# A change to a kernel

A Trainium2 kernel in raw Bass. Each change is traced through the code before it is run; then its result is given, and at the end why.

## The inputs

From the reference program:

~~~python
kernel_name = 'mk_cond_resid_d4_seqx_r2_62f061'
~~~

The reference program's inputs, by name, type and shape:

~~~text
x: float32 [2, 2048, 512]
cond_1024: float32 [2, 512]
L0_cond_Wx: float32 [512, 512]
L0_cond_Wh: float32 [512, 512]
L0_cond_b: float32 [512]
L2_cond_W_ih: float32 [512, 512]
L2_cond_W_hh: float32 [512, 512]
L2_cond_b_ih: float32 [512]
L2_cond_b_hh: float32 [512]
L3_cond_Wz: float32 [1024, 512]
L3_cond_bz: float32 [512]
L3_cond_Wr: float32 [1024, 512]
L3_cond_br: float32 [512]
L3_cond_Wh: float32 [1024, 512]
L3_cond_bh: float32 [512]
L3_cond_Wp: float32 [512, 512]
L3_cond_bp: float32 [512]
~~~

## The kernel

This version passes the check below. Parts that the changes do not touch are left out, as marked.

~~~python
import concourse.bass as bass
from concourse import mybir
from contextlib import ExitStack
B, T, D = 2, 2048, 512
P = 128
QUAD = 32
NJ = P // QUAD
KT = D // P
STEPS = QUAD // B
# ... lines 10 to 16 stand in the diff
GATE_PIECES = ((0, PROP), (PROP, HALF), (HALF, STEPS))
KH = KT // 2
W = P // 2
PARTS = 3
SPLIT_OPS = (2 * PARTS - 1) * KT
def cond_resid_kernel(nc, xT, condT, w_rnn_x, w_rnn_h, b_rnn, w_ih, w_hh, b_ih, b_hh,
                      w_rc_x, w_z_x, w_r_h, w_z_h, w_c_h, b_rcz, w_p, b_p, rnn_spill, gates_spill, out):
# ... lines 24 to 27 left out
    with ctx:
        def sb(name, *free, dtype=fp32):
            return ctx.enter_context(nc.sbuf_tensor(name, [P, *free], dtype))[:]
        def sem(name):
            return ctx.enter_context(nc.semaphore(name))
        def piece_sems(name):
            return [sem(name + "_low"), sem(name + "_high")]
        rnn_x = sb("rnn_x", KT, D)
        rnn_h = sb("rnn_h", KT, NJ, P)
        rnn_h_parts = sb("rnn_h_parts", KT, NJ, PARTS, P, dtype=bf16)
        z_h_parts = sb("z_h_parts", KT, NJ, PARTS, P, dtype=bf16)
        ih = sb("ih", KT, D)
        hh = sb("hh", KT, D)
        rcz_x = sb("rcz_x", KT, NJ, 3 * P)
        r_h = sb("r_h", KT, D)
        z_h = sb("z_h", KT, NJ, P)
        c_h = sb("c_h", KT, D)
# ... lines 45 to 52 stand in the diff
        zeros = sb("zeros", QUAD)
        cond = sb("cond", KT, B)
        ones = sb("ones", QUAD)
        x_next = sb("x_next", KT, ROWS)
        x_mid = sb("x_mid", KT, ROWS)
        rnn_hist = sb("rnn_hist", KT, ROWS)
        rnn_rows = sb("rnn_rows", P)
        gates_rows = sb("gates_rows", 3, P)
        rnn_seeds = sb("rnn_seeds", STEPS, P)
        gates_seeds = sb("gates_seeds", STEPS, 3, P)
        x1 = sb("x1", KT, ROWS)
        qx = sb("qx", KT, ROWS)
        qx_half = sb("qx_half", 2, ROWS)
        qx_sum = sb("qx_sum", ROWS)
        logit = sb("logit", ROWS)
        top = sb("top", STEPS)
        shifted = sb("shifted", ROWS)
        expd = sb("expd", ROWS)
        denom = sb("denom", STEPS)
        inv = sb("inv", STEPS)
        weight = sb("weight", ROWS)
        weight1 = sb("weight1", ROWS)
        x2 = sb("x2", KT, ROWS)
        mid_T = sb("mid_T", KT, ROWS)
# ... lines 77 to 82 stand in the diff
        h_term_T = sb("h_term_T", KT, QUAD)
        l_state, l_pre = sb("l_state", KT, PARTS, B), sb("l_pre", KT, B)
        l_T, z_T = sb("l_T", KT, QUAD), sb("z_T", KT, QUAD)
        r_tanh, z_tanh = sb("r_tanh", KT, B), sb("z_tanh", KT, B)
        z_pre = sb("z_pre", KT, B)
# ... lines 88 to 92 left out
        def part(h, q, k=slice(0, KT)):
            k0, k1 = (k.start, k.stop) if isinstance(k, slice) else (k, k + 1)
            first = B * SCAN * k0 + SCAN - 1 + q
            words = h[:, first:first + B * SCAN * (k1 - k0) - SCAN + 1:SCAN]
            return words.rearrange("p (k b) -> p k b", b=B) if isinstance(k, slice) else words
# ... lines 98 to 109 left out
        ps_z, ps_l, ps_mid, ps_p = (bank(n) for n in ("ps_z", "ps_l", "ps_mid", "ps_p"))
# ... lines 111 to 115 left out
        logits_at, rnn_in_at = slice(0, ROWS), slice(3 * P, 4 * P)
        loaded_rnn, loaded_ih, loaded_gru = sem("loaded_rnn"), sem("loaded_ih"), sem("loaded_gru")
        x_next_loaded, x_mid_loaded, stored = sem("x_next_loaded"), sem("x_mid_loaded"), sem("stored")
        banks_clear, banks_open, ones_set, states_set = sem("banks_clear"), sem("banks_open"), sem("ones_set"), sem("states_set")
        h_term_product, h_term_T_done = sem("h_term_product"), sem("h_term_T_done")
        h_term_a_done, h_term_ready = sem("h_term_a_done"), sem("h_term_ready")
        l_seeded, l_product, l_T_done, l_pre_done, l_tanh_done = (
            sem(n) for n in ("l_seeded", "l_product", "l_T_done", "l_pre_done", "l_tanh_done"))
        l_state_done, l_rest_done, l_ready = sem("l_state_done"), sem("l_rest_done"), sem("l_ready")
        cond_split, rnn_weight_parts = sem("cond_split"), sem("rnn_weight_parts")
        c_weights_halved = sem("c_weights_halved")
        loaded_z, z_weight_parts = sem("loaded_z"), sem("z_weight_parts")
        h_rest_done, h_parts_ready, z_pre_done = sem("h_rest_done"), sem("h_parts_ready"), sem("z_pre_done")
        r_seeded, r_product = sem("r_seeded"), piece_sems("r_product")
        r_T_done, r_tanh_done = piece_sems("r_T_done"), piece_sems("r_tanh_done")
        z_seeded, z_product, z_T_done, z_tanh_done = (sem(n) for n in ("z_seeded", "z_product", "z_T_done", "z_tanh_done"))
        c_seeded, c_product = sem("c_seeded"), piece_sems("c_product")
        c_T_done = piece_sems("c_T_done")
        c_and_kept_done, c_tanh_high_done = sem("c_and_kept_done"), sem("c_tanh_high_done")
        rh_ready = piece_sems("rh_ready")
        state_ready, h_pre_ready = piece_sems("state_ready"), piece_sems("h_pre_ready")
        p_seeded, p_product, p_T_done = sem("p_seeded"), sem("p_product"), sem("p_T_done")
        x1_done, qx_done, qx_half_done, qx_sum_done = (sem(n) for n in ("x1_done", "qx_done", "qx_half_done", "qx_sum_done"))
        logit_product, logit_done, top_done, shifted_done = (sem(n) for n in ("logit_product", "logit_done", "top_done", "shifted_done"))
# ... lines 140 to 148 stand in the diff
        gates_fetched = [sem("gates_fetched_%d" % first) for first, _ in GATE_PIECES]
        y_ready, x3_ready = sem("y_ready"), sem("x3_ready")
        def after(engine, semaphore, count):
            if not isinstance(count, int) or count > 0:
                engine.wait_ge(semaphore, count)
        def running(i):
# ... lines 155 to 160 stand in the diff
            return not isinstance(i, int) or LAG <= i + 1 < CHUNKS + LAG
        def group(i, u):
            return GROUPS * (i - LAG) + u // PROP + 1
        def scanned(i, t, u):
            if u % PROP == PROP - 1:
                return h_pre, h_pre_ready, group(i, u)
            return h_odd if u % 2 else h_even, state_ready, t + AHEAD + 1
        def entering(u):
            return h_even if u % 2 else h_odd
        def rnn_behind(i, u):
            return not isinstance(i, int) or 0 < STEPS * i + u <= STEPS * CHUNKS
        def last_step(i, u):
            return isinstance(i, int) and i == CHUNKS + LAG - 1 and u == STEPS - 1
        def rnn_runs(i, u):
            return not isinstance(i, int) or STEPS * i + u < STEPS * CHUNKS
        def all_iterations(engine, iteration):
            for i in range(LAG + 1):
                iteration(i)
            with nc.Fori(LAG + 1, CHUNKS - 2, engines=[engine.engine], hint_back_edge=engine.engine == mybir.EngineType.DVE) as i:
                iteration(i)
            for i in range(CHUNKS - 2, CHUNKS + LAG):
# ... lines 182 to 185 left out
        def _(sp):
            sp.dma_start(x_next[:, :, :], xT[0, :, :, :]).then_inc(x_next_loaded, 16)
            for tile, dram in ((rnn_x, w_rnn_x), (bias_rnn, b_rnn), (cond, condT), (rnn_h.rearrange("p k j n -> p k (j n)"), w_rnn_h)):
                sp.dma_start(tile, dram).then_inc(loaded_rnn, 16)
            sp.dma_start(x_mid[:, :, :], xT[0, :, :, :]).then_inc(x_mid_loaded, 16)
            for tile, dram in ((hh, w_hh), (bias_ih, b_ih), (bias_hh, b_hh), (ih, w_ih)):
                sp.dma_start(tile, dram).then_inc(loaded_ih, 16)
            def spill_rnn(chunk):
                sp.wait_ge(rnn_rows_done, chunk + 1)
                for half in range(2):
                    after(sp, rnn_fetched[half], 16 * B * chunk)
# ... lines 197 to 214 stand in the diff
                                     gates_spill.rearrange("(j t b) g n -> j t b g n", j=NJ, b=B)[:, steps, b, gates, :])\
# ... lines 216 to 222 stand in the diff
            sp.dma_start(z_h.rearrange("p k j n -> p k (j n)"), w_z_h).then_inc(loaded_z, 16)
            for tile, dram in ((rcz_x[:, :, :, 0:2 * P], w_rc_x), (rcz_x[:, :, :, 2 * P:3 * P], w_z_x.rearrange("p k (j n) -> p k j n", j=NJ)), (bias_rcz, b_rcz), (bias_p, b_p), (r_h, w_r_h), (c_h, w_c_h), (prop_w, w_p)):
# ... lines 225 to 253 stand in the diff
            all_iterations(sp, iteration)
            sp.wait_ge(stored, 16 * CHUNKS)
        @block.gpsimd
        def _(pool):
            tt = nc.gpsimd.tensor_tensor
            nc.gpsimd.memset(ones[:, :], 1.0).then_inc(ones_set, 1)
# ... lines 260 to 265 stand in the diff
            tt(h_term_a[:, :, :], h_term_T[:, :, 0:B], bias_hh[:, :].unsqueeze(2).to_broadcast([P, KT, B]), ALU.add).then_inc(h_term_a_done, 1)
            pool.wait_ge(h_term_a_done, 1)
            tt(h_term[:, :, :], h_term_a[:, :, :], bias_ih[:, :].unsqueeze(2).to_broadcast([P, KT, B]), ALU.add).then_inc(h_term_ready, 1)
            pool.wait_ge(h_term_ready, 1)
            for k in range(KT):
                last = tt(h_rep[:, k, :].rearrange("p (t b) -> p t b", b=B), zeros[:, :].rearrange("p (t b) -> p t b", b=B),
                          h_term[:, k, :].unsqueeze(1).to_broadcast([P, STEPS, B]), ALU.add)
            last.then_inc(h_rep_ready, 1)
            def output(i, u):
                t = STEPS * (i - LAG) + u
# ... lines 276 to 278 left out
                tt(y[:, :, rows], x3[:, :, rows], part(h, 0), ALU.add).then_inc(y_ready, 1)
            def split(i, u):
                t = STEPS * i + u
                pool.wait_ge(l_state_done, t + 1)
                tt(l_state[:, :, 1, :], l_state[:, :, 0, :], top_halves(l_state[:, :, 0, :]), ALU.subtract).then_inc(l_rest_done, 1)
# ... lines 284 to 286 left out
                tt(l_state[:, :, 2, :], l_state[:, :, 1, :], top_halves(l_state[:, :, 1, :]), ALU.subtract).then_inc(l_ready, 1)
            def by_step(tile):
                return tile.rearrange("p (t b) -> p t b", b=B)
            def iteration(i):
                rnn, mid, gru, proj = running(i)
                if gru:
                    after(pool, stored, 16 * (i - LAG))
                for u in range(STEPS):
                    if gru and u > 0:
                        output(i, u - 1)
                    if mid and u == 5:
                        pool.wait_ge(expd_done, i)
                        tt(denom[:, :], by_step(expd[:, :])[:, :, 0], by_step(expd[:, :])[:, :, 1], ALU.add).then_inc(denom_done, 1)
                    if rnn_behind(i, u):
                        split(i, u - 1)
                    if mid and u == 0:
                        pool.wait_ge(l_tanh_done, STEPS * i)
                        pool.wait_ge(x_mid_loaded, 16 * i)
                        tt(x1[:, :, :], x_mid[:, :, :], rnn_hist[:, :, :], ALU.add).then_inc(x1_done, 1)
                    if mid and u == 1:
                        pool.wait_ge(x1_done, i)
                        for k in range(KT):
                            last = tt(by_step(qx[:, k, :]), by_step(x1[:, k, :]), cond[:, k, :].unsqueeze(1).to_broadcast([P, STEPS, B]), ALU.mult)
                        last.then_inc(qx_done, 1)
                    if mid and u == 2:
                        pool.wait_ge(qx_done, i)
                        tt(qx_half[:, :, :], qx[:, 0:2, :], qx[:, 2:4, :], ALU.add).then_inc(qx_half_done, 1)
                        pool.wait_ge(qx_half_done, i)
                        tt(qx_sum[:, :], qx_half[:, 0, :], qx_half[:, 1, :], ALU.add).then_inc(qx_sum_done, 1)
                    if mid and u == 4:
                        pool.wait_ge(top_done, i)
                        tt(by_step(shifted[:, :]), by_step(logit[:, :]), top[:, :].unsqueeze(2).to_broadcast([P, STEPS, B]),
                           ALU.subtract).then_inc(shifted_done, 1)
                    if mid and u == 5:
                        pool.wait_ge(inv_done, i)
                        tt(by_step(weight[:, :]), by_step(expd[:, :]), inv[:, :].unsqueeze(2).to_broadcast([P, STEPS, B]),
                           ALU.mult).then_inc(weight_done, 1)
                        pool.wait_ge(weight_done, i)
                        tt(weight1[:, :], weight[:, :], ones[:, :], ALU.add).then_inc(weight1_done, 1)
                        pool.wait_ge(weight1_done, i)
                        tt(x2[:, :, :], x1[:, :, :], weight1[:, :].unsqueeze(1).to_broadcast([P, KT, ROWS]), ALU.mult).then_inc(x2_done, 1)
                    if mid and u == 9:
                        pool.wait_ge(mid_tanh_done, i)
                        tt(x3_new[:, :, :], x2[:, :, :], mid_tanh[:, :, :], ALU.add).then_inc(x3_new_done, 1)
# ... lines 331 to 339 stand in the diff
            def product(psum, rows, stationary, weights, width=P, seeded=False):
                for k in range(KT):
                    for j in range(NJ):
                        last = nc.tensor.matmul(psum[QUAD * j:QUAD * j + rows, 0:width], stationary(k), weights(k, j),
                                                start=(k == 0 and not seeded), stop=(k == KT - 1), skip_group_check=seeded)
                return last
            def seeded_product(psum, stationary, w, tiles):
                for k in tiles:
                    for j in range(NJ):
                        last = nc.tensor.matmul(psum[QUAD * j:QUAD * j + B, 0:P], stationary(k), w[:, k, P * j:P * (j + 1)],
                                                start=False, stop=(k == KT - 1), skip_group_check=True)
                return last
            def product_in_parts(psum, state_parts, w_parts, tiles=range(KT)):
                for k in tiles:
                    for q in range(PARTS):
                        for j in range(NJ):
                            last = nc.tensor.matmul(psum[QUAD * j:QUAD * j + PARTS * B, 0:P], state_parts(k), w_parts[:, k, j, q, :],
                                                    start=False, stop=(k == KT - 1 and q == PARTS - 1), skip_group_check=True)
                return last
            def halved_product(pair, at, stationary, w, ready, count, done, early=((0, 0), (0, 1), (1, 0))):
                def piece(k, n):
                    for j in range(NJ):
                        last = nc.tensor.matmul(pair[QUAD * j:QUAD * j + B, n, at:at + W], stationary(k), w[:, k, P * j + W * n:P * j + W * (n + 1)],
                                                start=False, stop=(k == KT - 1), skip_group_check=True)
                    return last
                pe.wait_ge(ready[0], count)
                for k, n in early:
                    piece(k, n)
                pe.wait_ge(ready[1], count)
                for n in range(2):
                    for k in range(KT):
                        if (k, n) not in early:
                            last = piece(k, n)
                    last.then_inc(done[n], 1)
            def open_bank(psum):
                for j in range(NJ):
                    last = nc.tensor.matmul(psum[QUAD * j:QUAD * (j + 1), 0:P], zeros[:, :], rnn_x[:, 0, 0:P], start=True, stop=True)
# ... lines 377 to 407 stand in the diff
                pe.wait_ge(mid_seeded, i)
                product(ps_mid, ROWS, lambda k: x2[:, k, :], columns(ih), seeded=True).then_inc(mid_product, 1)
# ... lines 410 to 416 stand in the diff
                if gru:
                    h = entering(u)
                    halved_product(ps_r, R_AT, lambda k: part(h, 0, k), r_h, state_ready, t, r_product)
                    pe.wait_ge(h_parts_ready, t)
                    product_in_parts(ps_z, lambda k: state_columns(h, k), z_h_parts).then_inc(z_product, 1)
                    halved_product(ps_c, C_AT, lambda k: rh[:, k, :], c_h, rh_ready, t, c_product)
                if rnn:
                    if not gru:
                        pe.wait_ge(l_seeded, t + 1)
                    after(pe, l_ready, t)
                    state = lambda k: rows_of(top_halves(l_state[:, k, :, :]))
                    product_in_parts(ps_l, state, rnn_h_parts, range(0, 1))
                    if advance is not None:
                        advance()
                    product_in_parts(ps_l, state, rnn_h_parts, range(1, KT)).then_inc(l_product, 1)
                elif advance is not None:
                    advance()
            def propagation(g):
                for n, k in enumerate(PIECES):
                    pe.wait_ge(h_pre_ready[n], g)
                    last = seeded_product(ps_p, lambda k: part(h_pre, 0, k), prop_w, range(k.start, k.stop))
                last.then_inc(p_product, 1)
            for i in range(LAG):
                if i == 1:
                    pe.wait_ge(loaded_gru, 16 * 7)
                for u in range(STEPS):
# ... lines 443 to 464 stand in the diff
                pe.reg_add(even, even, 2)
                pe.reg_add(odd, odd, 2)
            def pair_of_steps(rnn):
                step(rnn, True, even, 0)
                step(rnn, True, odd, 1, two_steps_on)
            def next_group():
# ... lines 471 to 477 stand in the diff
                    return "chunks_" + name + "_" + part
                def arm(part):
                    return nc.body(label(part), valid_engines=[pe.engine])
                pe.addr_align(256, offset=0, max_nops=0)
                pe.br(label("pair"))
                with arm("pair"):
                    pair_of_steps(rnn)
                    pe.br_lt(even, stop, on_true=label("pair"), on_false=label("group"))
                with arm("group"):
                    propagation(groups)
                    pe.br_lt(even, after_mid, on_true=label("early"), on_false=label("late"))
# ... lines 489 to 495 stand in the diff
                    project_mid(chunk)
                    next_group()
                    pe.br(label("pair"))
                with arm("late"):
                    pe.br_lt(even, after_gates, on_true=label("gates"), on_false=label("last"))
                with arm("gates"):
                    project_gates(chunk)
# ... lines 503 to 510 stand in the diff
                nc.switch_bb(label("done"))
            def last_chunk():
                pe.br("tail_pair")
                with nc.body("tail_pair", valid_engines=[pe.engine]):
                    pair_of_steps(False)
                    pe.br_lt(even, stop, on_true="tail_pair", on_false="tail_group")
                with nc.body("tail_group", valid_engines=[pe.engine]):
                    propagation(groups)
                    next_group()
                    pe.br_lt(even, STEPS * (CHUNKS + LAG) - PROP, on_true="tail_pair", on_false="tail_end")
# ... lines 521 to 527 stand in the diff
        @block.vector
        def _(dve):
            tt = nc.vector.tensor_tensor
            for psum in (ps_r[:, 0, :], ps_r[:, 1, :], ps_z, ps_c[:, 0, :], ps_c[:, 1, :], ps_l, ps_mid, ps_p):
                last = nc.vector.memset(psum[:, :], 0.0)
            last.then_inc(banks_clear, 1)
# ... lines 534 to 537 left out
            for n, k in enumerate(((0, KH), (KH, KT))):
                nc.vector.memset(rh[:, k[0]:k[1], :], 0.0).then_inc(rh_ready[n], AHEAD - 1)
            for h in (h_even, h_odd):
                last = nc.vector.memset(part(h, 2), 0.0)
            last.then_inc(h_parts_ready, AHEAD - 1)
# ... lines 543 to 545 left out
            def transpose_piece(n, product, pair, at, pieces, T_done, count):
                dve.wait_ge(product[n], count)
                nc.vector.transpose(pieces[n].rearrange("p k r -> p (k r)"), pair[:, n, at:at + W]).then_inc(T_done[n], 1)
            def flat(tile):
                return tile.rearrange("p k r -> p (k r)")
            def rnn_input_rows(chunk):
                dve.wait_ge(rnn_in_product, chunk + 1)
                after(dve, rnn_spilled, 16 * chunk)
                tt(rnn_rows[:, :], ps_mid[:, rnn_in_at], bias_rnn[:, :], ALU.add).then_inc(rnn_rows_done, 1)
            dve.wait_ge(loaded_rnn, 16 * 4)
            rnn_input_rows(0)
            for n, k in enumerate(PIECES):
                nc.vector.tensor_copy(part(h_odd, 0, k), cond[:, k, :]).then_inc(state_ready[n], AHEAD)
            nc.vector.tensor_copy(l_state[:, :, 0, :], cond[:, :, :]).then_inc(cond_split, 1)
            dve.wait_ge(cond_split, 1)
            tt(l_state[:, :, 1, :], l_state[:, :, 0, :], top_halves(l_state[:, :, 0, :]), ALU.subtract).then_inc(cond_split, 1)
            dve.wait_ge(cond_split, 2)
            tt(l_state[:, :, 2, :], l_state[:, :, 1, :], top_halves(l_state[:, :, 1, :]), ALU.subtract).then_inc(states_set, 1)
            def split_weights(w, w_parts, done, ops):
                for n in ops:
                    stage, k = n // KT, n % KT
                    after(dve, done, n - KT + 1)
                    if stage % 2 == 0:
                        nc.vector.tensor_copy(w_parts[:, k, :, stage // 2, :], w[:, k, :, :]).then_inc(done, 1)
                    else:
                        tt(w[:, k, :, :], w[:, k, :, :], w_parts[:, k, :, stage // 2, :], ALU.subtract).then_inc(done, 1)
# ... lines 572 to 578 stand in the diff
                transposed(flat(l_T[:, :, :]), ps_l).then_inc(l_T_done, 1)
            def summed_parts(tile, rows):
                return nc.vector.tensor_reduce(tile[:, :, :], rows, mybir.AxisListType.X, ALU.add)
            def rnn_pre(i, u):
                dve.wait_ge(l_T_done, STEPS * i + u + 1)
                summed_parts(l_pre, l_T[:, :, 0:PARTS * B].rearrange("p k (q b) -> p k b q", b=B)).then_inc(l_pre_done, 1)
            def split_state(i, u):
                t = STEPS * (i - LAG) + u
                h = entering(u)
                dve.wait_ge(state_ready[1], t + AHEAD)
                after(dve, y_ready, t - 1)
                tt(part(h, 1), part(h, 0), part_top(h, 0), ALU.subtract).then_inc(h_rest_done, 1)
# ... lines 591 to 593 left out
                tt(part(h, 2), part(h, 1), part_top(h, 1), ALU.subtract).then_inc(h_parts_ready, 1)
            def iteration(i):
                rnn, mid, gru, proj = running(i)
                for u in range(STEPS):
                    t = STEPS * (i - LAG) + u
                    if gru:
                        split_state(i, u)
                    if rnn_behind(i, u) and not gru:
                        rnn_T(i, u - 1)
                        rnn_pre(i, u - 1)
                    if gru:
                        transpose_piece(0, r_product, ps_r, R_AT, r_T, r_T_done, t + 1)
                        if rnn_behind(i, u):
                            rnn_pre(i, u - 1)
                        transpose_piece(1, r_product, ps_r, R_AT, r_T, r_T_done, t + 1)
                        for n, k in enumerate(PIECES):
                            dve.wait_ge(r_tanh_done[n], t + 1)
                            nc.vector.scalar_tensor_tensor(rh[:, k, :], r_tanh[:, k, :], 1.0, part(entering(u), 0, k), ALU.add, ALU.mult).then_inc(rh_ready[n], 1)
                        dve.wait_ge(z_product, t + 1)
                        transposed(flat(z_T[:, :, :]), ps_z).then_inc(z_T_done, 1)
# ... lines 614 to 620 stand in the diff
                        dve.wait_ge(mid_product, i)
                        transposed(flat(mid_T[:, :, :]), ps_mid).then_inc(mid_T_done, 1)
                    if mid and u == 4:
                        dve.wait_ge(logit_done, i)
                        pair = logit[:, :].rearrange("p (t b) -> p t b", b=B)
                        tt(top[:, :], pair[:, :, 0], pair[:, :, 1], ALU.max).then_inc(top_done, 1)
                    if mid and u == 5:
                        dve.wait_ge(denom_done, i)
                        nc.vector.reciprocal(inv[:, :], denom[:, :]).then_inc(inv_done, 1)
                    if gru:
                        transpose_piece(0, c_product, ps_c, C_AT, c_T, c_T_done, t + 1)
                        dve.wait_ge(z_tanh_done, t + 1)
                        nc.vector.scalar_tensor_tensor(scan_add[:, :, :, 1], z_tanh[:, :, :], 1.0, part(entering(u), 0), ALU.add, ALU.mult).then_inc(c_and_kept_done, 1)
                        transpose_piece(1, c_product, ps_c, C_AT, c_T, c_T_done, t + 1)
                        h, ready, _ = scanned(i, t, u)
                        for n, k in enumerate(PIECES):
# ... lines 637 to 640 left out
                            nc.vector.tensor_tensor_scan(scan_row(h, k),
                                                         scan_mul[:, k, :, :].rearrange("p k b s -> p (k b s)"),
                                                         scan_add[:, k, :, :].rearrange("p k b s -> p (k b s)"),
                                                         0.0, ALU.mult, ALU.add).then_inc(ready[n], 1)
# ... lines 645 to 656 left out
        def _(act):
            def seed(psum, rows):
                return nc.scalar.activation(psum[:, 0:P], rows, ACT.Copy)
            def seed_pair(pair, at, rows):
                return nc.scalar.activation(pair[:, :, at:at + W], rows.rearrange("p (h n) -> p h n", h=2), ACT.Copy)
            def seed_rnn(i, u):
# ... lines 663 to 665 left out
                seed(ps_l, rnn_seeds[:, u, :]).then_inc(l_seeded, 1)
            def seed_gate(i, u, gate, psum, T_done, seeded):
                for piece, (first, _) in enumerate(GATE_PIECES):
                    if u == first:
                        act.wait_ge(gates_fetched[piece], 16 * 2 * B * (i - LAG + 1))
                after(act, T_done, STEPS * (i - LAG) + u)
                if gate == 2:
                    seed(psum, gates_seeds[:, u, gate, :]).then_inc(seeded, 1)
                else:
                    seed_pair(psum, R_AT if gate == 0 else C_AT, gates_seeds[:, u, gate, :]).then_inc(seeded, 1)
            def seed_next_gate(i, u, gate, psum, T_done, seeded):
                if u < STEPS - 1:
                    seed_gate(i, u + 1, gate, psum, T_done, seeded)
                elif next_gru(i):
                    seed_gate(i + 1, 0, gate, psum, T_done, seeded)
            def rnn_state(i, u):
                act.wait_ge(l_pre_done, STEPS * i + u + 1)
                nc.scalar.activation(l_state[:, :, 0, :], l_pre[:, :, :], ACT.Tanh).then_inc(l_state_done, 1)
            def rnn_tanh(i, u):
# ... lines 685 to 691 stand in the diff
                for u in range(STEPS):
                    t = STEPS * (i - LAG) + u
                    if rnn_behind(i, u) and not gru:
                        rnn_state(i, u - 1)
# ... lines 696 to 715 stand in the diff
                    if mid and u == 10:
                        if isinstance(i, int) and i == 1:
                            act.wait_ge(loaded_gru, 16 * 7)
                        nc.scalar.activation(ps_mid[:, 0:3 * P], bias_rcz[:, :, :].rearrange("p g n -> p (g n)"), ACT.Copy).then_inc(gates_in_seeded, 1)
# ... lines 720 to 726 stand in the diff
                            nc.scalar.activation(r_tanh[:, k, :], r_T[n][:, :, 0:B], ACT.Tanh, scale=0.5).then_inc(r_tanh_done[n], 1)
                            if rnn_behind(i, u):
                                if n == 0:
                                    rnn_state(i, u - 1)
                                else:
                                    rnn_tanh(i, u - 1)
                        if rnn:
                            seed_rnn(i, u)
                    if gru:
# ... lines 736 to 738 left out
                        nc.scalar.activation(z_tanh[:, :, :], z_pre[:, :, :], ACT.Tanh, scale=-0.5).then_inc(z_tanh_done, 1)
                        act.wait_ge(z_tanh_done, t + 1)
                        nc.scalar.activation(scan_mul[:, :, :, 1], z_tanh[:, :, :], ACT.Copy, bias=1.0, scale=-1.0)
# ... lines 742 to 749 left out
                    if u % PROP == PROP - 1:
                        if gru and not last_step(i, u):
# ... lines 752 to 755 left out
                            seed(ps_p, bias_p[:, :]).then_inc(p_seeded, 1)
                            seed_next_gate(i, u, 1, ps_c, c_T_done[1], c_seeded)
                if isinstance(i, int) and i == LAG - 1:
                    act.wait_ge(loaded_gru, 16 * 7)
                    seed(ps_p, bias_p[:, :]).then_inc(p_seeded, 1)
# ... lines 761 to 774 left out
        return np.ascontiguousarray(np.repeat(b.reshape(NJ, P), QUAD, axis=0))
# ... lines 776 to 792 left out
    args.append(nc.dram_tensor("gates_spill", (P, 3, P), mybir.dt.float32, kind="Internal").ap())
# ... lines 794 to 798 left out
~~~

## The check

Each version is built for the chip and then run in the instruction-level simulator with its race detector on. The run must end, and the outputs must be finite and agree with the reference within bounds. A version can fail by a data race, a semaphore race, a deadlock, NaN or inf, wrong values, a read of memory that it has not written, or a refusal by the build. The simulator fills memory that was never written with NaN and refuses most reads of bytes that still belong to an earlier tile. The race detector takes semaphore waits and drains, with what follows from them, as order. Queue order serves between TensorE's matmuls and transposes, except in the row-tile case below; on another engine it does not order a compute instruction's write after an earlier compute instruction's read, whatever the distance. It also counts as data races, when nothing orders them, two engines on one PSUM bank and 32-partition quadrant, reads included; two matmuls from different row tiles of one tiling mode into one bank and quadrant; and two Pool instructions in which different Q7 cores both read or both write the same 16 partitions, the cores being counted from each operand's start partition. A wait on an engine's compute instruction covers its earlier compute instructions. Most reads of SBUF or PSUM bytes last written under another tensor's name are refused, padding included.

## Change 1, to the kernel above

~~~diff
--- before.py
+++ after.py
@@ -10,7 +10,7 @@
 ROWS = STEPS * B
 CHUNKS = T // STEPS
 PROP = 4
-LAG = 2
+LAG = 3
 GROUPS = STEPS // PROP
 HALF = STEPS // 2
 AHEAD = STEPS * LAG
@@ -45,8 +45,9 @@
         prop_w = sb("prop_w", KT, D)
         bias_ih = sb("bias_ih", KT)
         bias_hh = sb("bias_hh", KT)
-        mid_seeds = sb("mid_seeds", 2, P)
-        h_rows, bias_rnn = mid_seeds[:, 0, :], mid_seeds[:, 1, :]
+        chunk_seeds = sb("chunk_seeds", 2, P)
+        zero_rows, bias_rnn = chunk_seeds[:, 0, :], chunk_seeds[:, 1, :]
+        h_rows = sb("h_rows", P)
         h_rep = sb("h_rep", KT, ROWS)
         bias_rcz = sb("bias_rcz", 3, P)
         bias_p = sb("bias_p", P)
@@ -77,6 +78,7 @@
         mid_tanh = sb("mid_tanh", KT, ROWS)
         x3_new = sb("x3_new", KT, ROWS)
         x3 = sb("x3", KT, ROWS)
+        x3_held = sb("x3_held", KT, ROWS)
         y = sb("y", KT, ROWS)
         h_term = sb("h_term", KT, B)
         h_term_a = sb("h_term_a", KT, B)
@@ -140,9 +142,10 @@
         expd_done, denom_done, inv_done, weight_done = (sem(n) for n in ("expd_done", "denom_done", "inv_done", "weight_done"))
         weight1_done, x2_done, mid_product, mid_T_done = (sem(n) for n in ("weight1_done", "x2_done", "mid_product", "mid_T_done"))
         mid_tanh_done, x3_new_done, gates_in_product = (sem(n) for n in ("mid_tanh_done", "x3_new_done", "gates_in_product"))
-        gates_rows_done = sem("gates_rows_done")
+        rc_rows_done, z_rows_done = sem("rc_rows_done"), sem("z_rows_done")
         rnn_in_product, rnn_rows_done = sem("rnn_in_product"), sem("rnn_rows_done")
         mid_seeded, gates_in_seeded = sem("mid_seeded"), sem("gates_in_seeded")
+        chunk_seeded, z_in_product, x3_held_ready = sem("chunk_seeded"), sem("z_in_product"), sem("x3_held_ready")
         h_rep_ready, h_rows_done = sem("h_rep_ready"), sem("h_rows_done")
         rnn_spilled, gates_spilled, seeds_clear = sem("rnn_spilled"), sem("gates_spilled"), sem("seeds_clear")
         rnn_fetched = [sem("rnn_fetched_0"), sem("rnn_fetched_1")]
@@ -155,6 +158,8 @@
             if not isinstance(i, int):
                 return True, True, True, True
             return i < CHUNKS, 1 <= i <= CHUNKS, LAG <= i, i + 2 < CHUNKS
+        def gates_behind(i):
+            return not isinstance(i, int) or 2 <= i <= CHUNKS + 1
         def next_rnn(i):
             return not isinstance(i, int) or i + 1 < CHUNKS
         def next_gru(i):
@@ -197,18 +202,17 @@
                 sp.dma_start(rnn_spill, rnn_rows[:, :]).then_inc(rnn_spilled, 16)
             def fetch_rnn(chunk, half):
                 steps = slice(HALF * half, HALF * (half + 1))
-                sp.wait_ge(rnn_spilled, 16 * (chunk + 1))
+                if half == 0:
+                    sp.wait_ge(rnn_spilled, 16 * (chunk + 1))
                 after(sp, l_seeded, STEPS * chunk - STEPS + HALF * (half + 1))
                 for b in range(B):
                     sp.dma_start(rnn_seeds[b:P:QUAD, steps, :], rnn_spill.rearrange("(j t b) n -> j t b n", j=NJ, b=B)[:, steps, b, :])\
                       .then_inc(rnn_fetched[half], 16)
-            def fetch_gates(chunk, piece, gru_step=None):
+            def fetch_gates(chunk, piece, beside=None):
                 first, last = GATE_PIECES[piece]
                 steps = slice(first, last)
-                if piece == 0:
-                    sp.wait_ge(gates_spilled, 16 * (chunk + 1))
-                if gru_step is not None:
-                    sp.wait_ge(rh_ready[0], gru_step + AHEAD)
+                if beside is not None:
+                    sp.wait_ge(r_product[1], beside + 1)
                 for b in range(B):
                     for gates, row in ((slice(0, 2), b), (slice(2, 3), PARTS * b)):
                         sp.dma_start(gates_seeds[row:P:QUAD, steps, gates, :],
@@ -216,7 +220,7 @@
                           .then_inc(gates_fetched[piece], 16)
             sp.wait_ge(rnn_in_product, 1)
             sp.dma_start(x_next[:, :, :], xT[1, :, :, :]).then_inc(x_next_loaded, 16)
-            sp.wait_ge(seeds_clear, 3)
+            sp.wait_ge(seeds_clear, 4)
             spill_rnn(0)
             fetch_rnn(0, 0)
             fetch_rnn(0, 1)
@@ -225,29 +229,31 @@
                 sp.dma_start(tile, dram).then_inc(loaded_gru, 16)
             def iteration(i):
                 rnn, mid, gru, proj = running(i)
+                t = STEPS * (i - LAG)
+                if gru:
+                    fetch_gates(i - LAG, 2, t + PROP - 1)
+                if rnn and not (isinstance(i, int) and i == 0):
+                    fetch_rnn(i, 1)
                 if proj:
                     sp.wait_ge(rnn_in_product, i + 2)
                     sp.dma_start(x_next[:, :, :], xT[i + 2, :, :, :]).then_inc(x_next_loaded, 16)
+                if next_rnn(i):
+                    spill_rnn(i + 1)
+                if gates_behind(i):
+                    sp.wait_ge(rc_rows_done, i - 1)
+                    sp.wait_ge(z_rows_done, i - 1)
+                    for piece in range(3):
+                        after(sp, gates_fetched[piece], 16 * 2 * B * (i - 2))
+                    sp.dma_start(gates_spill, gates_rows[:, :, :]).then_inc(gates_spilled, 16)
+                    sp.wait_ge(gates_spilled, 16 * (i - 1))
                 if mid and (not isinstance(i, int) or i < CHUNKS):
                     sp.wait_ge(x1_done, i)
                     sp.dma_start(x_mid[:, :, :], xT[i, :, :, :]).then_inc(x_mid_loaded, 16)
-                if next_rnn(i):
-                    spill_rnn(i + 1)
-                if gru:
-                    fetch_gates(i - LAG, 2, STEPS * (i - LAG) + PROP - 1)
+                if gates_behind(i):
+                    fetch_gates(i - 2, 0, t + 2 * PROP - 1 if gru else None)
+                    fetch_gates(i - 2, 1, t + 3 * PROP - 1 if gru else None)
                 if next_rnn(i):
                     fetch_rnn(i + 1, 0)
-                if mid:
-                    if gru:
-                        sp.wait_ge(rh_ready[0], STEPS * i + PROP)
-                    for piece in range(3):
-                        after(sp, gates_fetched[piece], 16 * 2 * B * (i - 1))
-                    sp.wait_ge(gates_rows_done, i)
-                    sp.dma_start(gates_spill, gates_rows[:, :, :]).then_inc(gates_spilled, 16)
-                    fetch_gates(i - 1, 0)
-                    fetch_gates(i - 1, 1, STEPS * (i - LAG) + STEPS - 1 if gru else None)
-                if next_rnn(i):
-                    fetch_rnn(i + 1, 1)
                 if gru:
                     sp.wait_ge(y_ready, STEPS * (i - LAG + 1))
                     sp.dma_start(out[i - LAG, :, :, :], y[:, :, :]).then_inc(stored, 16)
@@ -260,6 +266,7 @@
             nc.gpsimd.memset(rnn_seeds[:, :, :], 0.0).then_inc(seeds_clear, 1)
             nc.gpsimd.memset(gates_seeds[:, :, :, :], 0.0).then_inc(seeds_clear, 1)
             nc.gpsimd.memset(zeros[:, :], 0.0).then_inc(seeds_clear, 1)
+            nc.gpsimd.memset(zero_rows, 0.0).then_inc(seeds_clear, 1)
             pool.wait_ge(loaded_rnn, 16 * 4)
             pool.wait_ge(loaded_ih, 16 * 4)
             pool.wait_ge(h_term_T_done, 1)
@@ -331,9 +338,13 @@
                 if gru:
                     output(i, STEPS - 1)
                     pool.wait_ge(y_ready, STEPS * (i - LAG + 1))
+                if gates_behind(i):
+                    pool.wait_ge(x3_held_ready, i - 1)
+                    tt(x3[:, :, :], x3_held[:, :, :], zeros[:, :].unsqueeze(1).to_broadcast([P, KT, ROWS]), ALU.add).then_inc(x3_ready, 1)
+                    pool.wait_ge(x3_ready, i - 1)
                 if mid:
-                    tt(x3[:, :, :], x2[:, :, :], mid_tanh[:, :, :], ALU.add).then_inc(x3_ready, 1)
-                    pool.wait_ge(x3_ready, i)
+                    tt(x3_held[:, :, :], x2[:, :, :], mid_tanh[:, :, :], ALU.add).then_inc(x3_held_ready, 1)
+                    pool.wait_ge(x3_held_ready, i)
             all_iterations(pool, iteration)
         @block.tensor
         def _(pe):
@@ -377,31 +388,32 @@
                 return last
             def columns(w):
                 return lambda k, j: w[:, k, P * j:P * (j + 1)]
-            def project_rnn_input(chunk, x_due=None):
+            def project_rnn_input(chunk, x_due=None, seeds_due=None):
                 pe.wait_ge(x_next_loaded, 16 * (chunk + 1) if x_due is None else x_due)
-                seeded = chunk is None or chunk > LAG
-                if not seeded:
-                    after(pe, rnn_rows_done, chunk)
+                seeded = not (isinstance(chunk, int) and chunk == 0)
+                if seeded:
+                    pe.wait_ge(chunk_seeded, chunk if seeds_due is None else seeds_due)
                 product(ps_mid[:, rnn_in_at], ROWS, lambda k: x_next[:, k, :], columns(rnn_x), seeded=seeded).then_inc(rnn_in_product, 1)
             pe.wait_ge(banks_clear, 1)
             pe.wait_ge(loaded_rnn, 16 * 4)
             project_rnn_input(0)
-            pe.wait_ge(seeds_clear, 3)
+            pe.wait_ge(seeds_clear, 4)
             for psum in (ps_l, ps_z, ps_p, ps_r[:, 0, :], ps_r[:, 1, :], ps_c[:, 0, :], ps_c[:, 1, :]):
                 open_bank(psum).then_inc(banks_open, 1)
-            project_rnn_input(1)
             pe.wait_ge(loaded_ih, 16 * 4)
+            pe.wait_ge(rnn_rows_done, 1)
             product(ps_mid, B, lambda k: cond[:, k, :], columns(hh)).then_inc(h_term_product, 1)
+            pe.wait_ge(h_term_T_done, 1)
+            for at in range(0, 4 * P, P):
+                open_bank(ps_mid[:, at:at + P]).then_inc(banks_open, 1)
             pe.wait_ge(states_set, 1)
             pe.wait_ge(ones_set, 1)
             pe.wait_ge(rnn_weight_parts, SPLIT_OPS)
-            def softmax_logits(i):
+            def softmax_logits(i, seeds_due=None):
                 pe.wait_ge(qx_sum_done, i)
+                pe.wait_ge(chunk_seeded, i + 1 if seeds_due is None else seeds_due)
                 for j in range(NJ):
-                    nc.tensor.matmul(ps_mid[QUAD * j:QUAD * (j + 1), logits_at], ones[:, :], qx_sum[:, :], start=True, stop=True)
-                for j in range(NJ):
-                    last = nc.tensor.matmul(ps_mid[QUAD * j:QUAD * (j + 1), :], zeros.bitcast(bf16)[:, 0:QUAD], rnn_h_parts[:, 0, :, 0, :],
-                                            start=False, stop=True, skip_group_check=True)
+                    last = nc.tensor.matmul(ps_mid[QUAD * j:QUAD * (j + 1), logits_at], ones[:, :], qx_sum[:, :], start=False, stop=True, skip_group_check=True)
                 last.then_inc(logit_product, 1)
             def project_mid(i):
                 pe.wait_ge(x2_done, i)
@@ -410,7 +422,9 @@
             def project_gates(i):
                 pe.wait_ge(x3_new_done, i)
                 pe.wait_ge(gates_in_seeded, i)
-                product(ps_mid, ROWS, lambda k: x3_new[:, k, :], lambda k, j: rcz_x[:, k, j, :], 3 * P, seeded=True).then_inc(gates_in_product, 1)
+                product(ps_mid, ROWS, lambda k: x3_new[:, k, :], lambda k, j: rcz_x[:, k, j, 0:2 * P], 2 * P, seeded=True).then_inc(gates_in_product, 1)
+            def project_z():
+                product(ps_mid[:, 2 * P:3 * P], ROWS, lambda k: x3_new[:, k, :], lambda k, j: rcz_x[:, k, j, 2 * P:3 * P], seeded=True).then_inc(z_in_product, 1)
             def rows_of(words):
                 return words.rearrange("p q b -> p (q b)")
             def step(rnn, gru, t, u, advance=None):
@@ -443,22 +457,24 @@
                     step(True, False, STEPS * i + u, u)
                     if i > 0 and u == 3:
                         softmax_logits(i)
+                    if u == 3:
+                        project_rnn_input(i + 1)
                     if i > 0 and u == 7:
                         project_mid(i)
                     if i > 0 and u == 11:
                         project_gates(i)
-                    if u == 15:
-                        project_rnn_input(i + 2)
+                    if i > 0 and u == 15:
+                        project_z()
             pe.wait_ge(r_seeded, 1)
             pe.wait_ge(c_seeded, 1)
             pe.wait_ge(p_seeded, 1)
             pe.wait_ge(z_seeded, 1)
             pe.wait_ge(c_weights_halved, 1)
             pe.wait_ge(z_weight_parts, SPLIT_OPS)
-            names = ("even", "odd", "stop", "groups", "chunk", "after_logits", "after_mid", "after_gates", "x_due")
-            even, odd, stop, groups, chunk, after_logits, after_mid, after_gates, x_due = (pe.alloc_register(n) for n in names)
+            names = ("even", "odd", "stop", "groups", "chunk", "after_logits", "after_mid", "after_gates", "x_due", "seeds_due")
+            even, odd, stop, groups, chunk, after_logits, after_mid, after_gates, x_due, seeds_due = (pe.alloc_register(n) for n in names)
             turns = {even: AHEAD, odd: AHEAD + 1, stop: AHEAD + PROP, groups: 1, chunk: LAG, after_logits: AHEAD + PROP + 1,
-                     after_mid: AHEAD + 2 * PROP + 1, after_gates: AHEAD + 3 * PROP + 1, x_due: 16 * (LAG + 3)}
+                     after_mid: AHEAD + 2 * PROP + 1, after_gates: AHEAD + 3 * PROP + 1, x_due: 16 * (LAG + 2), seeds_due: LAG + 1}
             for register, value in turns.items():
                 pe.reg_mov(register, value)
             def two_steps_on():
@@ -471,7 +487,7 @@
                 pe.reg_add(stop, stop, PROP)
                 pe.reg_add(groups, groups, 1)
             def next_chunk():
-                for register, gain in ((chunk, 1), (after_logits, STEPS), (after_mid, STEPS), (after_gates, STEPS), (x_due, 16)):
+                for register, gain in ((chunk, 1), (after_logits, STEPS), (after_mid, STEPS), (after_gates, STEPS), (x_due, 16), (seeds_due, 1)):
                     pe.reg_add(register, register, gain)
             def chunks(name, last, rnn, rnn_in):
                 def label(part):
@@ -489,7 +505,9 @@
                 with arm("early"):
                     pe.br_lt(even, after_logits, on_true=label("logits"), on_false=label("mid"))
                 with arm("logits"):
-                    softmax_logits(chunk)
+                    softmax_logits(chunk, seeds_due)
+                    if rnn_in:
+                        project_rnn_input(None, x_due, seeds_due)
                     next_group()
                     pe.br(label("pair"))
                 with arm("mid"):
@@ -503,8 +521,7 @@
                     next_group()
                     pe.br(label("pair"))
                 with arm("last"):
-                    if rnn_in:
-                        project_rnn_input(None, x_due)
+                    project_z()
                     next_group()
                     next_chunk()
                     pe.br_lt(chunk, last, on_true=label("pair"), on_false=label("done"))
@@ -521,7 +538,7 @@
                 nc.switch_bb("tail_end")
                 for n in range(2):
                     pair_of_steps(False)
-            chunks("full", CHUNKS - 2, True, True)
+            chunks("full", CHUNKS - 1, True, True)
             chunks("fed", CHUNKS, True, False)
             chunks("drain", CHUNKS + 1, False, False)
             last_chunk()
@@ -572,7 +589,6 @@
             split_weights(rnn_h, rnn_h_parts, rnn_weight_parts, range(SPLIT_OPS))
             dve.wait_ge(h_term_product, 1)
             transposed(flat(h_term_T[:, :, :]), ps_mid).then_inc(h_term_T_done, 1)
-            rnn_input_rows(1)
             dve.wait_ge(states_set, 1)
             def rnn_T(i, u):
                 dve.wait_ge(l_product, STEPS * i + u + 1)
@@ -614,7 +630,6 @@
                         dve.wait_ge(z_T_done, t + 1)
                         summed_parts(z_pre, z_T[:, :, 0:PARTS * B].rearrange("p k (b q) -> p k b q", b=B)).then_inc(z_pre_done, 1)
                     if u == 0 and isinstance(i, int) and i == 1:
-                        rnn_input_rows(2)
                         dve.wait_ge(h_rep_ready, 1)
                         transposed(h_rows, flat(h_rep[:, :, :])).then_inc(h_rows_done, 1)
                     if mid and u == 8:
@@ -685,7 +700,7 @@
                 if u == 0 and not (isinstance(i, int) and i == 0):
                     act.wait_ge(x1_done, i)
                 nc.scalar.activation(rnn_hist[:, :, B * (u % STEPS):B * (u % STEPS + 1)], l_pre[:, :, :], ACT.Tanh).then_inc(l_tanh_done, 1)
-            act.wait_ge(banks_open, 7)
+            act.wait_ge(banks_open, 11)
             act.wait_ge(states_set, 1)
             def iteration(i):
                 rnn, mid, gru, proj = running(i)
@@ -696,20 +711,25 @@
                         rnn_tanh(i, u - 1)
                     if rnn and not gru:
                         seed_rnn(i, u)
-                    if mid and u == 0 and next_rnn(i) and not (isinstance(i, int) and i == 1):
+                    if gates_behind(i) and u == 0:
+                        act.wait_ge(z_in_product, i - 1)
+                        after(act, gates_spilled, 16 * (i - 2))
+                        nc.scalar.activation(gates_rows[:, 2, :], ps_mid[:, 2 * P:3 * P], ACT.Copy).then_inc(z_rows_done, 1)
+                    if u == 1 and (mid or next_rnn(i)):
+                        after(act, rnn_rows_done, i + 1)
+                        nc.scalar.activation(ps_mid.rearrange("p (g n) -> p g n", g=4)[:, 0:4:3, :], chunk_seeds[:, :, :], ACT.Copy).then_inc(chunk_seeded, 1)
+                    if mid and u == 4:
+                        act.wait_ge(logit_product, i)
+                        nc.scalar.activation(logit[:, :], ps_mid[:, logits_at], ACT.Copy, scale=float(D) ** -0.5).then_inc(logit_done, 1)
+                    if u == 4 and next_rnn(i):
                         act.wait_ge(rnn_in_product, i + 2)
                         after(act, rnn_spilled, 16 * (i + 1))
                         nc.scalar.activation(rnn_rows[:, :], ps_mid[:, rnn_in_at], ACT.Copy).then_inc(rnn_rows_done, 1)
-                    if mid and u == 4:
-                        act.wait_ge(logit_product, i)
-                        nc.scalar.activation(logit[:, :], ps_mid[:, logits_at], ACT.Copy, scale=float(D) ** -0.5).then_inc(logit_done, 1)
                     if mid and u == 5:
                         act.wait_ge(logit_done, i)
                         if isinstance(i, int) and i == 1:
                             act.wait_ge(h_rows_done, 1)
-                        if next_rnn(i):
-                            act.wait_ge(rnn_rows_done, i + 2)
-                        nc.scalar.activation(ps_mid.rearrange("p (g n) -> p g n", g=4)[:, 0:4:3, :], mid_seeds[:, :, :], ACT.Copy).then_inc(mid_seeded, 1)
+                        seed(ps_mid, h_rows[:, :]).then_inc(mid_seeded, 1)
                     if mid and u == 9:
                         act.wait_ge(mid_T_done, i)
                         nc.scalar.activation(mid_tanh[:, :, :], mid_T[:, :, :], ACT.Tanh).then_inc(mid_tanh_done, 1)
@@ -720,7 +740,7 @@
                     if mid and u == 12:
                         act.wait_ge(gates_in_product, i)
                         after(act, gates_spilled, 16 * (i - 1))
-                        nc.scalar.activation(gates_rows[:, :, :].rearrange("p g n -> p (g n)"), ps_mid[:, 0:3 * P], ACT.Copy).then_inc(gates_rows_done, 1)
+                        nc.scalar.activation(gates_rows[:, 0:2, :].rearrange("p g n -> p (g n)"), ps_mid[:, 0:2 * P], ACT.Copy).then_inc(rc_rows_done, 1)
                     if gru:
                         for n, k in enumerate(PIECES):
                             act.wait_ge(r_T_done[n], t + 1)
~~~

### Trace

1. The diff, hunk by hunk.
 - `LAG = 3`, so `AHEAD` = 48.
 - `chunk_seeds` holds `zero_rows` and `bias_rnn`; `h_rows` becomes its own tile. `x3_held` is new.
 - `gates_rows_done` is split into `rc_rows_done` and `z_rows_done`. `chunk_seeded`, `z_in_product` and `x3_held_ready` are new.
 - `gates_behind(i)` is new: 2 <= i <= CHUNKS + 1.
 - SP: spills and fetches are reordered, and `fetch_gates` waits on `r_product[1]`. `seeds_clear` now counts to 4.
 - Pool: memset of `zero_rows`; `x3` is copied from `x3_held` one iteration later.
 - PE: `ps_mid` is opened in four column blocks. Logits are now `start=False`. `project_rnn_input` moves to u == 3, just after the logits. `project_z` runs at u == 15. A register `seeds_due` is added and the "full" limit becomes CHUNKS - 1.
 - DVE: `rnn_input_rows(1)` and `(2)` are removed.
 - ACT: waits for 11 `banks_open`, seeds `ps_mid` at u == 1, and reads z rows at u == 0, logits and rnn rows at u == 4, and r and c rows at u == 12.

2. Constants. STEPS = 32/2 = 16, ROWS = 32, CHUNKS = 2048/16 = 128. `ps_mid` is indexed up to 4 * P = 512 fp32, which is 2048 bytes, one whole bank. The Trainium skill's PSUM page says a bank is 2 KiB and that two engines on one bank and quadrant collide even at disjoint columns.

3. New names. Who writes `zero_rows` before ACT reads it? Pool's memset is the fourth `seeds_clear` increment. PE waits `seeds_clear, 4` before opening the banks, and ACT waits `banks_open, 11`. The count is seven banks plus four blocks of `ps_mid`, 11 in all. `bias_rnn` is covered by PE's `loaded_rnn` wait. `h_rows` is written by DVE, and ACT waits `h_rows_done, 1` at i = 1. These close.

4. Prologue on `ps_mid`. PE projects chunk 0 and DVE reads it, giving `rnn_rows_done` = 1. PE waits `rnn_rows_done, 1`, then computes the h term. DVE transposes that, and PE waits `h_term_T_done, 1` before `open_bank`. Each handover has a wait. The four openings each clear the whole bank's bits, and each then sets only its own 128 columns. Could that leave columns 0 to 383 with clear bits, so that a seed is overwritten? `start=True` clears the bits over the 2 KiB region, so after the last opening only columns 384 to 511 would be set. But `open_bank` multiplies zeros of K=128 by fp32 weights with `start=True` once per block, and no non-clearing write follows for columns 0:384. By the skill's zero-region rule, later `start=False` matmuls into columns 0:128 would then overwrite once and set the bits. At i = 1 the logits write there onto a zero seed, which does no harm, and they set those bits. Columns 128 to 383 are first written by `project_gates(1)`: its k = 0 matmul finds clear bits and overwrites the `bias_rcz` seed, which loses the c and z bias for chunk 0. That is a value fault, and its size depends on `bias_rcz`.

5. PE counts. At i = 3, `x_due` = 16 * 5 = 80, and x chunks 0 to 4 are five loads. `seeds_due` = 4, and ACT has seeded at i = 0, 1, 2, 3. "full" runs chunks 3 to 126 and projects inputs up to chunk 127; "fed" is 127; "drain" is 128. The tail ends at even = 16 * 131, so it covers 129 and 130. These agree.

6. ACT and PE at u == 3 and 4, for i = 1. PE runs step 3, then `softmax_logits(1)`, whose last matmul increments `logit_product`. It goes straight on to `project_rnn_input(2)`. That waits `x_next_loaded` >= 48, which SP starts after `rnn_in_product, 2`, and `chunk_seeded, 2`, which the logits have already required. It then issues 16 matmuls into `ps_mid[:, 384:512]`.
 ACT at u == 4 does `act.wait_ge(logit_product, i)` and reads `ps_mid[:, logits_at]`. Its wait `rnn_in_product, i + 2` comes only after that read.
 Does anything order the read against the matmuls? PE does not wait `logit_done` before them. ACT's earlier work at u == 4, `rnn_state(1, 3)`, rests on `l_product` of step 3, which PE increments before the logits. `seed_rnn(1, 4)` follows `l_T_done` of the same step as far as printed. None of it covers the input projection. The logit read covers quadrants 0 to 3, and the projection writes quadrants 0 to 3 of the same bank. The two are unordered, and the check counts that as a race.

7. Middle trips. The "logits" arm does `softmax_logits(chunk, seeds_due)` and then `project_rnn_input(None, x_due, seeds_due)`, again with only waits already satisfied by seeds and loads. The same conflict recurs for chunks 3 to 126.

8. `project_z` at u == 15 against ACT's read of columns 0 to 255 at u == 12. `project_z` has no wait of its own. PE at steps 13 to 15 depends on later ACT products: `l_seeded` in the prologue, the r tanh chain through `rh_ready` in gru steps. A wait on an engine's compute instruction covers its earlier compute instructions, so this read is ordered. No such step lies between the logits and the input projection.

9. ACT's seed at u == 1, last trips. `after(act, rnn_rows_done, i + 1)` is guarded by `mid or next_rnn(i)`. DVE gives one increment, and ACT's u == 4 gives one for each of i = 0 to 126, so 128 in all. At i = 127 the wait is for 128, which is met. At i = 128 `mid` is true and the wait asks for 129, which no printed line supplies. ACT would stop there, and PE would stop on `rh_ready`. This is a certain hang, but 127 iterations after step 6.

10. `x3_held`. Pool copies chunk i-2 to `x3` with `zeros` after y is done, then refills `x3_held`. `mid_tanh` and `x2` are next rewritten after that on the visible chain. The count i - 1 starts at 1 when i = 2, which fits.

11. Ranking. The unordered bank access first occurs at i = 1, on every schedule of the semaphores. The lost seed of step 4 would show only in final outputs, and the hang of step 9 comes at i = 128. The race detector should stop the run first, on ACT's logit read against the input projection in `ps_mid`.

Verdict before the run: it fails with a data race (chance of passing: 3 in 100).

### Result

The version failed with a data race.

~~~text
PsumBankConflict: PSUM bank conflict (core 0): Activation READ(ps_mid) and the earlier PE WRITE(ps_mid) both use PSUM bank 2, partitions 0-31, and nothing orders them: the earlier instruction is PE instruction #1069 and engine Activation is only synchronized with PE instructions through #1056.
Prior Instruction I-2613 :  PE Matmult out=[dt.float32@ps_mid_set+384:[[512, 32], [1, 128]]] in=[dt.float32@rnn_x_set+1536:[[2048, 128], [1, 128]], dt.float32@x_next_set+96:[[128, 128], [1, 32]]] start_tensor_calc=False stop_tensor_calc=True tile_size=(128, 32) tile_position=(0, 0) 
Current Instruction I-10067 : ACT Activation wait:S[logit_product]>=1 out=[dt.float32@logit_set:[[32, 128], [1, 32]]] in=[dt.float32@ps_mid_set:[[512, 128], [1, 32]], 0, 0.04419417382415922, 0] func=ActivationFunctionType.Copy  update:S[logit_done]++1
~~~

## Trying a fix

Step 6 found it: PE #1069 is a `project_rnn_input` matmul writing `ps_mid` from column 384; ACT's logit read has waited only `logit_product`, synchronizing through #1056. ACT must also wait `rnn_in_product` first. Steps 9 and 4 need mending too: an unreachable count, and cleared bank bits.

~~~diff
--- before.py
+++ after.py
@@ -383,7 +383,7 @@
                             last = piece(k, n)
                     last.then_inc(done[n], 1)
-            def open_bank(psum):
+            def open_bank(psum, start=True):
                 for j in range(NJ):
-                    last = nc.tensor.matmul(psum[QUAD * j:QUAD * (j + 1), 0:P], zeros[:, :], rnn_x[:, 0, 0:P], start=True, stop=True)
+                    last = nc.tensor.matmul(psum[QUAD * j:QUAD * (j + 1), 0:P], zeros[:, :], rnn_x[:, 0, 0:P], start=start, stop=True, skip_group_check=not start)
                 return last
             def columns(w):
@@ -406,5 +406,5 @@
             pe.wait_ge(h_term_T_done, 1)
             for at in range(0, 4 * P, P):
-                open_bank(ps_mid[:, at:at + P]).then_inc(banks_open, 1)
+                open_bank(ps_mid[:, at:at + P], start=(at == 0)).then_inc(banks_open, 1)
             pe.wait_ge(states_set, 1)
             pe.wait_ge(ones_set, 1)
@@ -717,8 +717,10 @@
                         nc.scalar.activation(gates_rows[:, 2, :], ps_mid[:, 2 * P:3 * P], ACT.Copy).then_inc(z_rows_done, 1)
                     if u == 1 and (mid or next_rnn(i)):
-                        after(act, rnn_rows_done, i + 1)
+                        after(act, rnn_rows_done, min(i + 1, CHUNKS) if isinstance(i, int) else i + 1)
                         nc.scalar.activation(ps_mid.rearrange("p (g n) -> p g n", g=4)[:, 0:4:3, :], chunk_seeds[:, :, :], ACT.Copy).then_inc(chunk_seeded, 1)
                     if mid and u == 4:
                         act.wait_ge(logit_product, i)
+                        if next_rnn(i):
+                            act.wait_ge(rnn_in_product, i + 2)
                         nc.scalar.activation(logit[:, :], ps_mid[:, logits_at], ACT.Copy, scale=float(D) ** -0.5).then_inc(logit_done, 1)
                     if u == 4 and next_rnn(i):
~~~

ACT now reads the logits after the projection, and the next `ps_mid` write on PE waits `mid_seeded`, which follows both reads. The projection needs only an earlier load and seed, so no cycle appears. The capped count lets chunk 128 seed, and one clearing start leaves all 512 columns set. The remaining risk is another unordered access in the reordered fetches or in unprinted lines. Chance of passing: 77 in 100.

The patched version passed the check.

The pass confirms that ACT's wait on `rnn_in_product` before the logit read cures the ordering fault; the patched version was not run on a chip. The read no longer overlaps the projection, and the later wait on the same count is redundant on every trip but i = 0, where no logits are read. A wait of PE for `logit_done` before the projection would also order the pair; that was not run. No run shows that the capped count or the `open_bank` hunk was needed: the first rests on step 9's count, the second on the zero-region rule.

## Why change 1 failed

The rule is in the check text: two engines on one PSUM bank and quadrant, unordered, are a conflict even at disjoint columns.

Before the change the input projection ran at u = 15, and PE's next work in `ps_mid` after `logit_product` waited for `mid_seeded`, which ACT gives after reading the logits.

A chip would be exposed too. The Trainium skill's PSUM page measures such an overlap of a ScalarE read and a TensorE write as `PSUM_COLLISION`, with mostly wrong data in the read. Whether the two overlap in time on a chip in this kernel was not measured.

The trace in hindsight. The verdict before the run was right. Step 6 decided it, with the exact pair; step 8 soundly explains why `project_z` escapes.

Step 4 is false in two places. "Columns 128 to 383 are first written by `project_gates(1)`": it writes columns 0 to 255, and `project_z` writes 256 to 383. The logits "set those bits": `logits_at` covers only columns 0 to 31, so by the PSUM page's whole-bank clearing the `h_rows` seed in columns 32 to 127 was also in doubt. Of the four openings of `ps_mid`, the patched version lets only the first clear the bank.

Step 9's hang holds by count: 1 + 127 = 128 increments against a wait for 129. The failing run stopped before it; the patched version removes it with `min(i + 1, CHUNKS)`.

To carry over. When a matmul product is moved directly behind another in the same PSUM bank and quadrant, check that the first product's reader on another engine is ordered either after the second product or before it, even at disjoint columns. When a handover moves to a new trip condition, recount its waits at the last trip where it runs.
